# A change to a kernel

A Trainium2 kernel in raw Bass. Each change is traced through the code before it is run; then its result is given, and at the end why.

## The inputs

From the reference program:

~~~python
kernel_name = 'mk_gnn_resnorm_d2_gnn_r8_830ef0'
~~~

The reference program's inputs, by name, type and shape:

~~~text
x: float32 [6250, 64]
src: int32 [200000]
dst: int32 [200000]
edge_type_5: int32 [200000]
edge_weight: float32 [200000]
edge_weight_n2: float32 [200000]
L0_gnn_W0: float32 [5, 64, 64]
L0_gnn_Al0: float32 [5, 64, 64]
L0_gnn_Ar0: float32 [5, 64, 64]
L0_gnn_W1: float32 [5, 64, 64]
L0_gnn_Al1: float32 [5, 64, 64]
L0_gnn_Ar1: float32 [5, 64, 64]
L0_gnn_Wres: float32 [64, 64]
L0_gnn_bres: float32 [64]
L1_gnn_W: float32 [64, 64]
L1_gnn_b: float32 [64]
L1_gnn_deg_coeff: float32 [2]
L1_gnn_coeff_param: float32 [3]
L1_gnn_scale_param: float32 [1]
~~~

## The kernel

This version passes the check below. Parts that the changes do not touch are left out, as marked.

~~~python
from contextlib import ExitStack, contextmanager
import concourse.bass as bass
from concourse import mybir
F32 = mybir.dt.float32
I32 = mybir.dt.int32
ALU = mybir.AluOpType
ACT = mybir.ActivationFunctionType
AX = mybir.AxisListType
DVE, POOL, SP = mybir.EngineType.DVE, mybir.EngineType.Pool, mybir.EngineType.SP
AE = mybir.EngineType.Activation
P = 128
F = 64
T = 5
# ... lines 14 to 19 left out
NT = -(-NODES // P)
# ... lines 21 to 24 left out
JT = 14
ROWLEN = JT * P
ET = ROWS * JT
# ... lines 28 to 32 left out
STRIP = P
# ... lines 34 to 37 left out
RB = 4
HT = JT // 2
SPG = 4
G0 = 42
R1 = (GROUPS - G0) * SPG
# ... lines 43 to 46 left out
BT = 8
# ... lines 48 to 52 left out
A_IDX, A_W, A_BASE, A_REL, A_LO, A_KEY = range(6)
A_DST, A_SRC = A_REL, A_LO
NA = 6
TINY = 1e-30
def take(eng, sem, n=1):
    eng.wait_ge(sem, n).then_inc(sem, -n)
def build(nc, A, out):
    ctx = ExitStack()
    with ctx:
        scopes = []
        def sem(name, keep=False):
            if keep or not scopes:
# ... lines 65 to 69 left out
        def scope():
# ... lines 71 to 73 left out
            sems = sorted(scopes.pop(), key=lambda s: s.num)
# ... lines 75 to 90 left out
        edge = sb("edge", [P, NA, ET + RB * JT])
# ... lines 92 to 110 left out
        tab_l = [nc.dram_tensor(f"messages{l}", [NPAD * T, F], F32) for l in range(2)]
# ... lines 112 to 126 left out
        with scope() as s1, nc.Block() as block:
# ... lines 128 to 133 left out
            off_f = sb("off_f", [P, 2, JT], F32, s1)
# ... lines 135 to 156 left out
            def _(sp):
# ... lines 158 to 160 left out
                for dst, src in ((raw_s, A["src"]), (raw_d, A["dst"]), (raw_t, A["edge_type_5"]),
                                 (row[:, A_W, :], A["edge_weight"]), (row[:, A_BASE, :], A["edge_weight_n2"])):
# ... lines 163 to 177 left out
            def _(pool):
# ... lines 179 to 181 left out
                pool.memset(edge[:, :, ET:ET + RB * JT], 0.0).then_inc(s_idm, 1)
# ... lines 183 to 192 left out
                pool.iota(iota_p[:, :], [[0, 1]], base=NPAD, channel_multiplier=1,
                          allow_small_or_imprecise_dtypes=True).then_inc(s_id, 1)
                pool.iota(iota_f[:, :], [[1, NT * TWIN]], base=0, channel_multiplier=0,
                          allow_small_or_imprecise_dtypes=True).then_inc(s_id, 1)
            @block.scalar
            def _(act):
# ... lines 199 to 210 left out
                for l in range(2):
                    act.wait_ge(s_wt, l + 1)
                    act.activation(wt[l][:, :, :], ps_w[l][0:F, 0:T * F].rearrange("k (t n) -> k t n", t=T), ACT.Copy).then_inc(s_wtc, 1)
                act.wait_ge(s_csm, 1)
                act.activation(csm[:, 0:3], csm[:, 0:3], ACT.Exp, accum_out=csm[:, 3:4]).then_inc(a, 1)
                act.activation(csm[:, 5:6], csm[:, 4:5], ACT.Exp, scale=-1.0).then_inc(a, 1)
                act.wait_ge(a, 2)
                act.activation(csm[:, 6:7], csm[:, 5:6], ACT.Ln, bias=1.0).then_inc(a, 1)
                def copy(i, q):
                    act.activation(xs[q][:, :].rearrange("p (c f) -> p c f", f=F), x_sb[:, bass.ds(i * CH, CH), :], ACT.Copy).then_inc(s_xs, 1)
                def keep(i, q):
                    take(act, s_xturned)
                    for k, m in ((0, 4), (1, CH - 4)):
                        last = act.activation(feat[:, bass.ds(i * (CH * P) + k * 4 * P, m * P)], ps_turn[q][0:F, k * 512:k * 512 + m * P], ACT.Copy)
                    last.then_inc(s_xkept, 1)
                act.wait_ge(s_x, 32)
                chunks(act, copy, keep)
                act.wait_ge(s_xkept, NCH)
                act.wait_ge(s_z, 1)
                act.activation(lg[0:ROWS, :], lg[0:ROWS, :], ACT.Exp, scale=-1.0).then_inc(a, 1)
# ... lines 231 to 233 left out
                for q in range(2):
                    act.sem_inc(s_turn_free[q], 1)
                with act.Fori(0, JT // 2) as i:
                    for q in range(2):
                        take(act, s_turn_free[q])
                        act.activation(turn[0:ROWS, q, :, :], row[0:ROWS, :, bass.ds(i * (2 * P) + q * P, P)], ACT.Copy).then_inc(s_turn_in[q], 1)
            @block.vector
            def _(dve):
# ... lines 242 to 251 left out
                dve.memset(row[tail_row:ROWS, A_W, :], 0.0).then_inc(s_pad, 1)
# ... lines 253 to 285 left out
                dve.tensor_copy(off_i[R, :].rearrange("p (b k) -> p b k", b=2)[:, :, 0:HT], off_f[R, 0, :].rearrange("p (b k) -> p b k", b=2)).then_inc(s_off, 1)
# ... lines 287 to 289 left out
                link(dve.tensor_tensor(key.rearrange("p (j q) -> p j q", q=P), raw_d[R, :].rearrange("p (j q) -> p j q", q=P),
                                       off_f[R, 1, :].rearrange("p (j o) -> p j o", o=1).to_broadcast([ROWS, JT, P]), ALU.subtract))
# ... lines 292 to 307 left out
                link(dve.tensor_tensor(base, base, row[R, A_W, :], ALU.mult))
# ... lines 309 to 317 left out
                for q in range(2):
                    dve.sem_inc(s_turned_free[q], 1)
                with dve.Fori(0, JT // 2) as i:
                    for q in range(2):
                        take(dve, s_turned[q])
                        dve.sem_inc(s_turn_free[q], 1)
                        for h in range(2):
                            last = dve.tensor_copy(edge.ap().rearrange("p a (r j) -> p a r j", j=JT)[:, 3 * h:3 * h + 3, 0:ROWS, bass.ds(2 * i + q, 1)].rearrange("p a r j -> p a (r j)"),
# ... lines 326 to 328 left out
            def _(pe):
# ... lines 330 to 352 left out
                with pe.Fori(0, JT // 2) as i:
# ... lines 354 to 360 left out
        def table_phase(layer):
# ... lines 362 to 364 left out
            with scope() as s2, nc.Block() as block:
# ... lines 366 to 383 left out
                def _(dve):
                    def inputs(i, q):
                        x = feat[:, bass.ds(i * (CH * P), CH * P)]
# ... lines 387 to 419 left out
                def _(sp):
                    rows = tab_l[layer].ap().rearrange("(i p t) f -> p i (t f)", p=P, t=T)
                    def store(i, q):
                        take(sp, s_msg)
                        sp.sem_inc(s_prod_free, 1)
                        sp.dma_start(rows[:, bass.ds(i * CH, CH), :], msg[q][:, :, :]).then_inc(s_out[q], 16)
                    for q in range(2):
                        sp.sem_inc(s_out[q], 16)
# ... lines 428 to 440 left out
                def _(act):
# ... lines 442 to 445 left out
                    def products(i, q):
                        take(act, s_prod_free)
                        for c in range(CH):
                            take(act, s_h)
                            if layer:
                                act.activation(skip[:, bass.ds(i * CH + c, 1), :].rearrange("p c f -> p (c f)"), ps_h[c][:, T * F + natt:ncol], ACT.Copy)
                            act.activation(prod[q][:, c, :], ps_h[c][:, 0:T * F + natt], ACT.Copy).then_inc(s_prod if c == CH - 1 else s_h_free, 1)
                        take(act, s_lk)
                        act.sem_inc(s_h_free, 1)
                        if layer == 0:
                            act.activation(lk[q][:, :, :], lk[q][:, :, :], ACT.Sigmoid).then_inc(s_att, 1)
                        else:
                            act.activation(lk[q][:, :, :], lk[q][:, :, :], ACT.Exp, scale=-1.0).then_inc(s_att, 1)
                    act.sem_inc(s_h_free, CH)
                    act.sem_inc(s_prod_free, 2)
                    chunks(act, inputs, products)
        def general_edges(n):
            with scope() as s5, nc.Block() as block:
# ... lines 464 to 468 left out
                s_pad, s_rows, s_f, s_z, s_zd = (sem(f"g_{k}{n}") for k in ("pad", "rows", "f", "z", "zd"))
                s_in, s_out, s_back = (sem(f"g_{k}{n}") for k in ("in", "out", "back"))
                @block.vector
                def _(dve):
# ... lines 473 to 478 left out
                    with dve.Fori(0, JT) as i:
                        take(dve, s_out)
                        for k, arr in enumerate((A_SRC, A_DST)):
                            last = dve.tensor_copy(edge.ap().rearrange("p a (r j) -> p a r j", j=JT)[:, arr, 0:ROWS, bass.ds(i, 1)].rearrange("p r j -> p (r j)"),
# ... lines 483 to 485 left out
                def _(act):
                    act.wait_ge(s_f, 1)
                    act.sem_inc(s_back, 1)
                    with act.Fori(0, JT) as i:
                        take(act, s_back)
                        act.activation(turn[0:ROWS, :, :], rowf[0:ROWS, :, bass.ds(i * P, P)], ACT.Copy).then_inc(s_in, 1)
                @block.tensor
                def _(pe):
                    with pe.Fori(0, JT) as i:
# ... lines 495 to 511 left out
        def edge_phase(n, tabs, width, key, tables):
            ng = len(tabs)
            with scope() as s3, nc.Block() as block:
                idx = sb(f"idx{n}", [P, 2, ng, BT], I32, s3)
                keyf = sb(f"keyf{n}", [P, 2, BT], F32, s3)
                rows = sb(f"rows{n}", [P, 2, ng, BT, width], F32, s3)
# ... lines 518 to 526 left out
                s_idx = [sem(f"s_idx{n}{q}") for q in range(2)]
                s_idx_free = [sem(f"s_idx_free{n}{q}") for q in range(2)]
                s_got = [sem(f"s_got{n}{q}", True) for q in range(2)]
                s_rows_free = [sem(f"s_rows_free{n}{q}") for q in range(2)]
                s_key, s_wm, s_sum = sem(f"s_key{n}"), sem(f"s_wm{n}"), sem(f"s_sum{n}")
# ... lines 532 to 537 left out
                def _(pool):
                    def gather(q, first=False):
                        take(pool, s_idx[q])
                        if not first:
                            take(pool, s_rows_free[q])
                        for g in range(ng):
                            for k in range(BT):
                                pool.indirect_dma_start(rows[:, q, g, k, :], None, tabs[g][0].ap(),
                                                        bass.IndirectOffsetOnAxis(ap=idx[:, q, g, k:k + 1], axis=0)).then_inc(s_got[q], 16)
                    def scatter(q, done=None):
                        take(pool, s_out)
                        for k in range(BT):
                            if done is not None:
                                pool.wait_ge(s_add[k], done).then_inc(s_out_free[1 - q], 1)
                            pool.indirect_dma_start(tables[k].ap(), bass.IndirectOffsetOnAxis(ap=sidx[:, q, k:k + 1], axis=0),
# ... lines 553 to 568 left out
                def _(act):
                    for q in range(2):
                        act.sem_inc(s_idx_free[q], 1)
                    with act.Fori(0, NB // 2) as i:
                        for q in range(2):
                            take(act, s_idx_free[q])
                            for g in range(ng):
                                last = act.activation(idx[:, q, g, :], edge[:, tabs[g][1], bass.ds(i * (2 * BT) + q * BT, BT)], ACT.Copy)
                            last.then_inc(s_idx[q], 1)
                            act.activation(keyf[:, q, :], edge[:, key, bass.ds(i * (2 * BT) + q * BT, BT)], ACT.Copy).then_inc(s_keyf, 1)
                @block.tensor
                def _(pe):
                    pe.sem_inc(s_key_free, 1)
                    with pe.Fori(0, NB // 2) as i:
                        for q in range(2):
# ... lines 584 to 589 left out
                            take(pe, s_wm)
# ... lines 591 to 594 left out
                def _(dve):
# ... lines 596 to 598 left out
                    for q in range(2):
                        dve.sem_inc(s_out_free[q], BT)
                    with dve.Fori(0, NB // 2) as i:
                        for q in range(2):
                            at = i * (2 * BT) + q * BT
                            take(dve, s_key)
                            kq = keyf[:, q, :].rearrange("p (k o) -> p k o", o=1).to_broadcast([P, BT, P])
                            link(dve.tensor_tensor(same[:, :, :], ps_key[:, :].rearrange("p (k c) -> p k c", k=BT), kq, ALU.is_equal))
                            dve.sem_inc(s_key_free, 1)
                            low = lower[:, :].rearrange("p (o c) -> p o c", o=1).to_broadcast([P, BT, P])
                            link(dve.tensor_tensor(before[:, :, :], same[:, :, :], low, ALU.mult))
                            link(dve.tensor_reduce(dup[:, 0, :], before[:, :, :], AX.X, ALU.max))
                            spare = iota_p[:, 0:1].to_broadcast([P, BT])
                            link(dve.tensor_tensor(dup[:, 1, :], spare, keyf[:, q, :], ALU.subtract))
                            link(dve.tensor_tensor(dup[:, 2, :], dup[:, 1, :], dup[:, 0, :], ALU.mult))
                            take(dve, s_out_free[q], BT)
                            link(dve.tensor_tensor(sidx[:, q, :], dup[:, 2, :], keyf[:, q, :], ALU.add))
                            dve.wait_ge(s_got[q], i * (16 * BT * ng) + 16 * BT * ng).then_inc(s_idx_free[q], 1)
                            if n < 2:
                                wq = edge[:, A_W, bass.ds(at, BT)].rearrange("p (k o) -> p k o", o=1).to_broadcast([P, BT, F])
                                dve.tensor_tensor(wmsg[:, :, :], rows[:, q, 0, :, :], wq, ALU.mult).then_inc(s_wm, 1)
                            else:
                                link(dve.tensor_tensor(wmsg[:, :, :], rows[:, q, 0, :, 0:F], rows[:, q, 1, :, 0:F], ALU.mult))
                                link(dve.tensor_reduce(sc[:, 0, :], wmsg[:, :, :], AX.X, ALU.add))
                                link(dve.tensor_tensor(sc[:, 1, :], rows[:, q, 0, :, F], rows[:, q, 1, :, F], ALU.mult))
                                link(dve.tensor_scalar(sc[:, 1, :], sc[:, 1, :], EPS_SIM, None, ALU.max))
                                link(dve.reciprocal(sc[:, 2, :], sc[:, 1, :]))
                                link(dve.tensor_tensor(sc[:, 0, :], sc[:, 0, :], sc[:, 2, :], ALU.mult))
                                link(dve.tensor_scalar(sc[:, 3, :], sc[:, 0, :], 0.0, coeff[:, 0:1], ALU.max, ALU.mult))
                                link(dve.tensor_scalar(sc[:, 4, :], sc[:, 0, :], 0.0, coeff[:, 1:2], ALU.min, ALU.mult))
                                link(dve.tensor_tensor(sc[:, 3, :], sc[:, 3, :], sc[:, 4, :], ALU.add))
                                link(dve.tensor_tensor(sc[:, 5, :], sc[:, 3, :], edge[:, A_BASE, bass.ds(at, BT)], ALU.mult))
                                cq = sc[:, 5, :].rearrange("p (k o) -> p k o", o=1).to_broadcast([P, BT, F])
                                dve.tensor_tensor(wmsg[:, :, :], rows[:, q, 1, :, 0:F], cq, ALU.mult).then_inc(s_wm, 1)
                            take(dve, s_sum)
                            dve.sem_inc(s_rows_free[q], 1)
                            dve.tensor_copy(outm[:, q, :, :], ps_sum[:, :].rearrange("p (k f) -> p k f", k=BT)).then_inc(s_out, 1)
        def general_sums(n):
            with scope() as s6, nc.Block() as block:
                buf = [sb(f"gbuf{n}{k}", [P, NT, F], F32, s6) for k in range(2)]
                s_load, s_used, v = [sem(f"s_load{n}{k}") for k in range(2)], sem(f"s_used{n}"), sem(f"v_sums{n}")
                @block.sync
                def _(sp):
                    for k in range(BT):
                        if k >= 2:
                            sp.wait_ge(s_used, k - 1)
                        sp.dma_start(buf[k % 2][:, :, :], sums[n][k].ap()[0:NPAD, :].rearrange("(i p) f -> p i f", p=P)).then_inc(s_load[k % 2], 16)
                @block.vector
                def _(dve):
                    for k in range(BT):
                        dve.wait_ge(s_load[k % 2], 16 * (k // 2 + 1))
                        if k:
                            dve.wait_ge(s_used, k)
                            dve.tensor_tensor(acc[:, :, :], acc[:, :, :], buf[k % 2][:, :, :], ALU.add).then_inc(s_used, 1)
                        else:
                            dve.tensor_copy(acc[:, :, :], buf[0][:, :, :]).then_inc(s_used, 1)
                for other in (block.scalar, block.tensor, block.gpsimd):
                    other(lambda eng: eng.sem_inc(v, 1))
        def general_path(n):
            general_edges(n)
            tabs = [(tab_l[n], A_IDX)] if n < 2 else [(tab_g, A_SRC), (tab_g, A_DST)]
            edge_phase(n, tabs, F if n < 2 else F + 1, A_DST if n < 2 else A_SRC, sums[n])
            general_sums(n)
        def fast_path(l):
            rows_it, sept_it = ((16, 24), (8, 8))[l]
            sept0, slot0 = ((0, 0), (G0 * SPG, G0 + 1))[l]
            tile0 = sept0 * HT
            tiles_it = sept_it * HT
            begin = [u * tiles_it // rows_it for u in range(rows_it + 1)]
            starts = {begin[u]: u for u in range(rows_it)}
            ends = {begin[u + 1] - 1: u for u in range(rows_it)}
            with scope() as s8, nc.Block() as block:
                KB = 4
                AHEAD = KB - 1
                strip = [sb(f"strip{l}{k}", [P, NT, STRIP], F32, s8) for k in range(2)]
                turned = [sb(f"turned{l}{k}", [P, 4 * P], F32, s8) for k in range(2)]
                idx = sb(f"fidx{l}", [P, RB, JT], I32, s8)
                rows = sb(f"frows{l}", [P, RB, JT, F], F32, s8)
                hot = sb(f"hot{l}", [P, 2, JT, WIN], F32, s8)
                hot_lo = sb(f"hot_lo{l}", [P, 2, HT, P], F32, s8)
                hot_key = sb(f"hot_key{l}", [P, KB, NT * TWIN], F32, s8)
                zcol = sb(f"zcol{l}", [P, 1], F32, s8)
                ps_sum = psum(f"fps_sum{l}", [P, 512], s8)
                ps_iota = psum(f"fps_iota{l}", [P, 512], s8)
                ps_b = [psum(f"fps_b{l}{k}", [P, 512], s8) for k in range(KB)]
# ... lines 684 to 690 stand in the diff
                s_t, s_t_free, s_piece = (fs(n) for n in ("t", "t_free", "piece"))
                v, v_agg, s_zc, s_iota = fs("v"), fs("v_agg"), fs("zc"), fs("iota")
                PIECES = [list(range(k, min(k + 4, NT))) for k in range(0, NT, 4)]
                PER = [PIECES[0:4], PIECES[4:8], PIECES[8:12], PIECES[12:13]]
                def side(k, piece):
                    return (piece[0] // 4 + (1 - k) * len(PIECES)) % 2
                @block.gpsimd
                def _(pool):
                    for q in range(RB):
                        pool.sem_inc(s_rows_free[q], 1)
                    with pool.Fori(0, LOOPS) as i:
                        for u in range(rows_it):
                            q = u % RB
                            take(pool, s_idx[q])
                            take(pool, s_rows_free[q])
                            for k in range(JT):
                                pool.indirect_dma_start(rows[:, q, k, :], None, tab_l[l].ap(),
                                                        bass.IndirectOffsetOnAxis(ap=idx[:, q, k:k + 1], axis=0)).then_inc(s_got[q], 16)
                @block.scalar
                def _(act):
                    def zero(part, n):
                        return act.activation(part, zcol[:, 0:1].rearrange("p (a b) -> p a b", a=1).to_broadcast([P, n, STRIP]), ACT.Copy)
                    def pieces(k, u):
                        for piece in PER[u]:
                            a, b = piece[0], piece[-1] + 1
                            j = side(k, piece)
                            take(act, s_t)
                            take(act, s_stored[j], 16)
                            act.activation(turned[j][:, 0:(b - a) * P], ps_t[j][:, 0:(b - a) * P], ACT.Copy).then_inc(s_t_free, 1)
                            zero(strip[k][:, a:b, :], b - a).then_inc(s_piece, 1)
                    def indices(u, row):
                        act.activation(idx[:, u % RB, :], edge[:, A_IDX, bass.ds(row * JT, JT)], ACT.Copy).then_inc(s_idx[u % RB], 1)
                    for u in range(RB):
                        indices(u, u)
                    for j in range(2):
                        act.sem_inc(s_stored[j], 16)
                    act.wait_ge(s_zc, 1)
                    zero(strip[0][:, :, :], NT).then_inc(s_zeroed[0], 1)
                    zero(strip[1][:, :, :], NT).then_inc(s_full[1], 1)
                    with act.Fori(0, LOOPS) as i:
                        for s in range(sept_it):
                            pieces(1 - s // SPG % 2, s % SPG)
# ... lines 733 to 740 stand in the diff
                        take(act, s_stored[j], 16)
                @block.sync
                def _(sp):
                    def store(slot, k):
                        for n, piece in enumerate(PIECES):
                            take(sp, s_piece)
                            if n == len(PIECES) - 1:
                                sp.sem_inc(s_zeroed[k], 1)
                            a, b = piece[0], piece[-1] + 1
                            j = side(k, piece)
                            sp.dma_start(adj.ap()[bass.ds(slot, 1), :, a * P:b * P].rearrange("o w n -> (o w) n"), turned[j][:, 0:(b - a) * P]).then_inc(s_stored[j], 16)
                    with sp.Fori(0, LOOPS) as i:
                        for j in range(sept_it // SPG):
                            store(i * (sept_it // SPG) + (j + slot0), 1 - j % 2)
                    store(LOOPS * (sept_it // SPG) + slot0, 1)
                @block.tensor
                def _(pe):
                    def turn(k, piece):
                        if piece[0] == 0:
                            take(pe, s_full[k])
                        take(pe, s_t_free)
                        for n, hi in enumerate(piece):
                            last = pe.transpose(ps_t[side(k, piece)][:, n * P:(n + 1) * P], strip[k][:, hi, :], ident[:, :])
                        last.then_inc(s_t, 1)
                    def sum_row(u):
                        take(pe, s_wm)
                        for k in range(JT):
                            last = pe.matmul(ps_sum[0:F, 0:WIN], rows[:, u % RB, k, :], hot[:, u % 2, k, :], start=(k == 0), stop=(k == JT - 1))
                        last.then_inc(s_agg, 1)
                    pe.sem_inc(s_t_free, 2)
                    with pe.Fori(0, LOOPS) as i:
                        for s in range(sept_it):
                            todo = list(PER[s % SPG])
                            for k in range(HT):
                                n = s * HT + k
                                take(pe, s_key)
                                pe.matmul(ps_b[n % KB][:, 0:NT * TWIN], hot_lo[:, s % 2, k, :], hot_key[:, n % KB, :], start=True, stop=True).then_inc(s_b, 1)
                                if starts.get(n, 0) > 0:
                                    sum_row(starts[n] - 1)
                                if todo and (k % 2 == 1 or k == HT - 1):
                                    turn(1 - s // SPG % 2, todo.pop(0))
                        sum_row(rows_it - 1)
                    for u in range(4):
                        for piece in PER[u]:
                            turn(1, piece)
                @block.vector
                def _(dve):
                    dve.memset(zcol[:, :], 0.0).then_inc(s_zc, 1)
                    dve.tensor_copy(ps_iota[:, 0:P], iota_f[:, 0:P]).then_inc(s_iota, 1)
                    dve.wait_ge(s_iota, 1)
                    dve.memset(feat[:, :], 0.0).then_inc(v_agg, 1)
                    dve.sem_inc(v, 1)
                    windows = {}
                    def per_edge(array, at, n, width):
                        return edge[:, array, bass.ds(at, n)].rearrange("p (k o) -> p k o", o=1).to_broadcast([P, n, width])
                    def one_hot(out_ap, array, at, n, width):
                        return dve.tensor_tensor(out_ap, ps_iota[:, 0:width].rearrange("p (o c) -> p o c", o=1).to_broadcast([P, n, width]),
                                                 per_edge(array, at, n, width), ALU.is_equal)
                    def key(i, n):
                        at = i * tiles_it + (n + tile0)
                        dve.tensor_scalar(hot_key[:, n % KB, :], iota_f[:, :], edge[:, A_KEY, bass.ds(at, 1)], edge[:, A_BASE, bass.ds(at, 1)],
                                          ALU.is_equal, ALU.mult).then_inc(s_key, 1)
                    def add_sums(u):
                        take(dve, s_agg)
                        dve.sem_inc(s_rows_free[u % RB], 1)
                        take(dve, v_agg)
                        part = feat[:, bass.ds(windows[u], WIN)]
                        dve.tensor_tensor(part, part, ps_sum[0:F, 0:WIN], ALU.add).then_inc(v_agg, 1)
                    one_hot(hot_lo[:, 0, :, :], A_LO, tile0, HT, P)
                    for n in range(AHEAD):
                        key(0, n)
                    with dve.Fori(0, LOOPS) as i:
                        for s in range(sept_it):
                            _, offv = nc.values_load_multi_w_load_instructions(offs[0:1, bass.ds(i * (sept_it * 8) + (s + sept0) * 8, HT)], engines=[DVE], min_val=0, max_val=STRIP - TWIN, skip_runtime_bounds_check_because="the windows were checked")
                            one_hot(hot_lo[:, (s + 1) % 2, :, :], A_LO, i * tiles_it + ((s + 1) * HT + tile0), HT, P)
                            st = s // SPG % 2
                            if s % SPG == 0:
                                take(dve, s_zeroed[st])
                            for k in range(HT):
                                n = s * HT + k
                                if n in starts:
                                    u = starts[n]
                                    row = i * rows_it + u
                                    _, (windows[u],) = nc.values_load_multi_w_load_instructions(firsts[0:1, bass.ds(2 * row, 1)], engines=[DVE], min_val=0, max_val=NODES - 1, skip_runtime_bounds_check_because="the windows were checked")
                                take(dve, s_b)
                                take(dve, v)
                                part = strip[st][:, :, bass.ds(offv[k], TWIN)]
                                dve.tensor_tensor(part, part, ps_b[n % KB][:, 0:NT * TWIN].rearrange("p (h w) -> p h w", w=TWIN), ALU.add).then_inc(v, 1)
                                key(i, n + AHEAD)
                                if n - 2 in starts:
                                    u = starts[n - 2]
                                    one_hot(hot[:, u % 2, :, :], A_REL, (i * rows_it + u) * JT, JT, WIN)
                                if starts.get(n - 3, 0) > 0:
                                    add_sums(starts[n - 3] - 1)
                                if s % SPG == SPG - 1 and k == HT - 1:
# ... lines 836 to 845 stand in the diff
        def last_rows():
            CB, NA, LAG = 4, 4, 3
            OWN = 6
            first_row, n_rows = R1, ROWS - R1
            before = [0] + READY[:-1]
            units, visits, first_of = [], [], []
            for c in range(NCH):
                first_of.append(len(units))
                for b in range(2 * c + 2):
                    ps = range(before[c] if b < 2 * c else 0, READY[c])
                    visits.append((b, len(units), len(units) + len(ps) - 1))
                    units += [(b, p) for p in ps]
            first_of.append(len(units))
            visit_of = {u: k for k, (b, lo, hi) in enumerate(visits) for u in range(lo, hi + 1)}
            again = {}
            for k, (b, lo, hi) in enumerate(visits):
                again[k] = [j for j in range(k) if visits[j][0] == b]
            STEPS = ["back", "ln", "std", "ln2", "xt0", "xk0", "xt1", "xk1", "wh", "skip", "store", "nrm", "unit", "ut0", "uk0", "ut1", "uk1", "win", "load"]
            needs = [max(0, 16 * (c + 1) + 1 - first_row) if c < NCH - 1 else n_rows for c in range(NCH)]
            plan, shared = [], {}
            chain = [(c, step) for c in range(NCH) for step in STEPS]
            done, todo_u = 0, 0
            def some(n, rows_added):
                nonlocal done, todo_u
                for _ in range(n):
                    for _ in range(2):
                        if done < len(chain) and rows_added >= needs[chain[done][0]]:
                            plan.append(("fin",) + chain[done])
                            done += 1
                    if todo_u < first_of[done // len(STEPS)]:
                        plan.append(("unit", todo_u))
                        todo_u += 1
            plan.append(("hot", 0))
            for r in range(n_rows):
                if r + 1 < n_rows:
                    plan.append(("hot", r + 1))
                some(OWN - 1, r)
                plan.append(("sum", r))
                some(1, r)
                plan.append(("add", r))
            alone = todo_u
            while done < len(chain) or todo_u < len(units):
                some(1, n_rows)
            on_pool = [u for u in range(alone, len(units)) if (u - alone) % 2 == 1]
            plan += [("unit", u) for u in range(len(units), len(units) + LAG + 2)]
            count = {}
            by = [0, 0]
            for u in range(len(units)):
                k = int(u in on_pool)
                by[k] += 1
                count[u] = (k, by[k])
            with ExitStack() as s4, scope() as s12, nc.Block() as block:
                unit_t = sb("unit_t", [P, NGPAD], F32, s4)
                wh_g = sb("wh_g", [P, GROUPS, F], F32, s4)
                unit_g = sb("unit_g", [P, PAIRS, STRIP], F32, s4)
                pos = sb("pos", [P, 2, 2, SB], F32, s4)
                idx = sb("lidx", [P, RB, JT], I32, s4)
                rows = sb("lrows", [P, RB, JT, F], F32, s4)
                hot = sb("lhot", [P, 2, JT, WIN], F32, s4)
                t1 = sb("t1", [P, CH, F], F32, s4)
                t2 = sb("t2", [P, CH, F], F32, s4)
                both = sb("both", [P, CH * P], F32, s4)
                nrm = sb("nrm", [P, NT], F32, s4)
                low = sb("low", [P, 2], F32, s4)
                adj_x = sb("adj_x", [P, 2, SB], F32, s4)
                con_x = sb("con_x", [P, 2, SB], F32, s4)
                spare_e = edge.ap()[:, A_LO:A_KEY + 1, :].rearrange("p a e -> p (a e)")
                spare_a = acc.ap().rearrange("p i f -> p (i f)")
                adj_b = [spare_e[:, k * 2 * SB:(k + 1) * 2 * SB].rearrange("p (g n) -> p g n", g=2) for k in range(NA - 1)] + [adj_x[:, :, :]]
                con = [spare_a[:, k * 2 * SB:(k + 1) * 2 * SB].rearrange("p (g n) -> p g n", g=2) for k in range(CB - 1)] + [con_x[:, :, :]]
                stage_u = both[:, :].rearrange("p (c a f) -> p c a f", c=CH, a=2)
                xt = both[0:F, :]
                out_t = sums_t
                ps_sum = psum("l_sum", [P, 512], s4)
                ps_h = psum("l_h", [P, 512], s4)
                ps_c = [psum(f"l_c{k}", [P, 2, 512], s4) for k in range(2)]
                ps_o = [psum(f"l_o{k}", [P, 512], s4) for k in range(2)]
                def ls(name):
                    return sem(f"l_{name}")
                s_idx, s_idx_free, s_rows_free = ([ls(f"{n}{q}") for q in range(RB)] for n in ("idx", "idx_free", "rows_free"))
                s_got = [sem(f"l_got{q}", True) for q in range(RB)]
                s_hot, s_agg, s_add = (ls(n) for n in ("hot", "agg", "add"))
# ... lines 928 to 933 left out
                s_zero, s_wz, s_tab, s_min, s_minT, v = (ls(n) for n in ("zero", "wz", "tab", "min", "minT", "v"))
# ... lines 935 to 947 left out
                def _(pool):
                    for q in range(RB):
                        pool.sem_inc(s_rows_free[q], 1)
                    with pool.Fori(0, n_rows // RB):
                        for q in range(RB):
                            take(pool, s_idx[q])
                            take(pool, s_rows_free[q])
                            for k in range(JT):
                                pool.indirect_dma_start(rows[:, q, k, :], None, tab_l[1].ap(),
                                                        bass.IndirectOffsetOnAxis(ap=idx[:, q, k:k + 1], axis=0)).then_inc(s_got[q], 16)
# ... lines 958 to 960 left out
                def _(sp):
# ... lines 962 to 970 left out
                    for event in plan:
# ... lines 972 to 976 left out
                        elif event[0] == "fin":
# ... lines 978 to 985 left out
                            elif step == "load":
                                sp.wait_ge(s_tab, 16 * (c + 1))
                                for g in groups_of(c):
                                    at = nc.values_load(firsts[0:1, 4 * g + 1:4 * g + 2], engines=[SP], min_val=0, max_val=NODES - 1, skip_runtime_bounds_check_because="dst is below the number of nodes")
                                    sp.dma_start(wh_g[:, g:g + 1, :], wh_rows.ap()[bass.ds(at, STRIP), :].rearrange("p (o f) -> p o f", o=1)).then_inc(s_whg[c], 16)
                    sp.wait_ge(s_whg[NCH - 1], 16 * len(groups_of(NCH - 1)))
                @block.tensor
                def _(pe):
# ... lines 994 to 1017 left out
                    def sum_row(r):
# ... lines 1019 to 1021 left out
                        pe.wait_ge(s_got[r % RB], (r // RB + 1) * JT * 16).then_inc(s_idx_free[r % RB], 1)
                        for k in range(JT):
                            last = pe.matmul(ps_sum[0:F, 0:WIN], rows[:, r % RB, k, :], hot[:, r % 2, k, :], start=(k == 0), stop=(k == JT - 1))
# ... lines 1025 to 1074 left out
                def _(act):
                    def indices(r):
                        act.activation(idx[:, r % RB, :], edge[:, A_IDX, (first_row + r) * JT:(first_row + r + 1) * JT], ACT.Copy).then_inc(s_idx[r % RB], 1)
                    def unit_kept(c, half):
                        lo, n = HALF[half]
                        at = (c * CH + lo) * P
                        act.activation(unit_t[:, at:at + n * P], ps_h[:, 0:n * P], ACT.Copy).then_inc(s_uk, 1)
                    for r in range(RB):
                        indices(r)
                    for event in plan:
                        if event[0] == "unit":
                            u = event[1]
                            if u < len(units):
                                act.wait_ge(s_c, u + 1)
                                act.activation(pos[:, u % 2, :, :], ps_c[u % 2][:, :, 0:SB], ACT.Relu, scale=coeff[:, 4:5]).then_inc(s_pos, 1)
                        elif event[0] == "add":
                            r = event[1]
                            if r + RB < n_rows:
                                take(act, s_idx_free[r % RB])
                                indices(r + RB)
                        elif event[0] == "fin":
# ... lines 1096 to 1099 left out
                            elif step in ("xk0", "xk1"):
# ... lines 1101 to 1103 left out
                                act.activation(xt[:, lo * P:(lo + n) * P], ps_h[0:F, 0:n * P], ACT.Copy).then_inc(s_xk, 1)
# ... lines 1105 to 1113 left out
                            elif step == "win":
                                act.wait_ge(s_uk, 2 * c + 2)
                                for g in groups_of(c):
                                    h, p = g % 2, g // 2
                                    at = nc.values_load(firsts[0:1, 4 * g + 1:4 * g + 2], engines=[AE], min_val=0, max_val=NODES - 1, skip_runtime_bounds_check_because="dst is below the number of nodes")
                                    act.activation(unit_g[h * F:(h + 1) * F, p, :], unit_t[h * F:(h + 1) * F, bass.ds(at, STRIP)], ACT.Copy).then_inc(s_win, 1)
                @block.vector
                def _(dve):
# ... lines 1122 to 1138 left out
                    def weights(r):
                        if r >= 2:
                            dve.wait_ge(s_agg, r - 1)
                        for j in range(JT):
                            at = (first_row + r) * JT + j
                            last = dve.tensor_scalar(hot[:, r % 2, j, :], iota_f[:, 0:WIN], edge[:, A_REL, at:at + 1], edge[:, A_W, at:at + 1], ALU.is_equal, ALU.mult)
                        last.then_inc(s_hot, 1)
                    def add_sums(r):
# ... lines 1147 to 1149 left out
                        dve.sem_inc(s_rows_free[r % RB], 1)
                        if r:
                            dve.wait_ge(s_add, r)
                        part = feat[:, bass.ds(window, WIN)]
# ... lines 1154 to 1222 left out
        def turn_back(name, cols, k, eye, own=False):
            with scope() as s9, nc.Block() as block:
# ... lines 1225 to 1228 left out
                def _(pool):
                    pool.sem_inc(s_sp, 1)
# ... lines 1231 to 1237 left out
                def _(act):
                    def keep(i, q):
                        take(act, s_out)
                        act.activation(acc[:, bass.ds(i * CH, CH), :], ps[q][:, 0:CH * F].rearrange("p (c f) -> p c f", f=F), ACT.Copy).then_inc(s_free, 1)
                    chunks(act, nothing, keep)
                @block.vector
                def _(dve):
                    def copy(i, q):
                        take(dve, s_free)
                        dve.tensor_copy(stage[q][0:k, :], cols[0:k, bass.ds(i * (CH * P), CH * P)]).then_inc(s_in, 1)
                    dve.sem_inc(s_free, 2)
# ... lines 1249 to 1262 left out
        def turn_in():
            with scope() as s15, nc.Block() as block:
# ... lines 1265 to 1268 left out
                def _(pool):
                    pool.sem_inc(s_sp, 1)
# ... lines 1271 to 1274 left out
                def _(act):
                    with act.Fori(0, NT) as i:
                        take(act, s_out)
                        act.activation(feat[:, bass.ds(i * P, P)], ps[:, :], ACT.Copy).then_inc(s_free, 1)
                @block.vector
                def _(dve):
                    dve.sem_inc(s_free, 1)
                    with dve.Fori(0, NT) as i:
                        take(dve, s_free)
                        dve.tensor_copy(ti[:, :], acc[:, bass.ds(i, 1), :].rearrange("p o f -> p (o f)")).then_inc(s_in, 1)
# ... lines 1285 to 1306 left out
        def normalise():
            with scope() as s11, nc.Block() as block:
              v, s_var, s_std = sem("v_n1"), sem("s_var1"), sem("s_std1")
              s_stage, s_turned, s_xt, s_wh, s_sq, s_nrm, s_pad = (sem(f"n_{k}") for k in ("stage", "turned", "xt", "wh", "sq", "nrm", "pad"))
# ... lines 1311 to 1314 left out
              ps_t = psum("ps_t2", [P, 2, 512], s11)
# ... lines 1316 to 1322 left out
              def _(sp):
                  sp.sem_inc(s_other, 1)
              @block.scalar
              def _(act):
                  def turned(i, q):
                      take(act, s_turned)
                      for k, m in ((0, 4), (1, CH - 4)):
                          last = act.activation(xt[q][0:F, k * 4 * P:(k * 4 + m) * P], ps_t[0:F, k, 0:m * P], ACT.Copy)
# ... lines 1331 to 1333 left out
                  chunks(act, turned, nothing)
# ... lines 1335 to 1337 left out
              def _(pe):
                  def turn(i, q):
                      take(pe, s_stage)
                      for c in range(CH):
                          last = pe.matmul(ps_t[0:F, c // 4, c % 4 * P:(c % 4 + 1) * P], stage[q][:, c * F:(c + 1) * F], ident[:, :], start=True, stop=True)
# ... lines 1343 to 1351 left out
              def _(dve):
# ... lines 1353 to 1355 left out
                  def copy(i, q):
                      dve.tensor_copy(stage[q][:, :].rearrange("p (c f) -> p c f", f=F), x_sb[:, bass.ds(i * CH, CH), :]).then_inc(s_stage, 1)
                  def bias(i, q):
                      take(dve, s_wh)
                      dve.tensor_tensor(skip[:, bass.ds(i * CH, CH), :], ps_h[q][:, 0:CH * F].rearrange("p (c f) -> p c f", f=F),
# ... lines 1361 to 1392 left out
        with nc.Else():
            with scope() as s16, nc.Block() as block:
# ... lines 1395 to 1405 left out
                for other in (block.scalar, block.tensor, block.gpsimd):
                    other(lambda eng: eng.sem_inc(s_o, 1))
            general_path(2)
            with scope() as _, nc.Block() as block:
# ... lines 1410 to 1414 left out
                for other in (block.scalar, block.tensor, block.gpsimd, block.sync):
                    other(lambda eng: eng.sem_inc(s_o, 1))
# ... lines 1417 to 1456 left out
~~~

## The check

Each version is built for the chip and then run in the instruction-level simulator with its race detector on. The run must end, and the outputs must be finite and agree with the reference within bounds. A version can fail by a data race, a semaphore race, a deadlock, NaN or inf, wrong values, a read of memory that it has not written, or a refusal by the build. The simulator fills memory that was never written with NaN and refuses most reads of bytes that still belong to an earlier tile. The race detector takes semaphore waits and drains, with what follows from them, as order. Queue order serves between TensorE's matmuls and transposes, except in the row-tile case below; on another engine it does not order a compute instruction's write after an earlier compute instruction's read, whatever the distance. It also counts as data races, when nothing orders them, two engines on one PSUM bank and 32-partition quadrant, reads included; two matmuls from different row tiles of one tiling mode into one bank and quadrant; and two Pool instructions in which different Q7 cores both read or both write the same 16 partitions, the cores being counted from each operand's start partition. A wait on an engine's compute instruction covers its earlier compute instructions. Most reads of SBUF or PSUM bytes last written under another tensor's name are refused, padding included.

## Change 1, to the kernel above

~~~diff
--- before.py
+++ after.py
@@ -684,7 +684,7 @@
                 ps_t = [psum(f"fps_t{l}{k}", [P, 512], s8) for k in range(2)]
                 def fs(name):
                     return sem(f"f{l}_{name}")
-                s_idx, s_idx_free, s_rows_free = ([fs(f"{n}{q}") for q in range(RB)] for n in ("idx", "idx_free", "rows_free"))
+                s_idx, s_rows_free = ([fs(f"{n}{q}") for q in range(RB)] for n in ("idx", "rows_free"))
                 s_got = [sem(f"f{l}_got{q}", True) for q in range(RB)]
                 s_wm, s_agg, s_key, s_b = (fs(n) for n in ("wm", "agg", "key", "b"))
                 s_full, s_zeroed, s_stored = ([fs(f"{n}{k}") for k in range(2)] for n in ("full", "zeroed", "stored"))
@@ -733,8 +733,11 @@
                             for n in range(s * HT, (s + 1) * HT):
                                 if n in ends:
                                     u = ends[n]
-                                    take(act, s_idx_free[u % RB])
+                                    act.wait_ge(s_got[u % RB], i * (rows_it // RB * JT * 16) + (u // RB + 1) * JT * 16)
                                     indices(u, i * rows_it + (u + RB))
+                                    for k in range(JT):
+                                        last = act.activation(rows[:, u % RB, k, :], rows[:, u % RB, k, :], ACT.Copy, scale=edge[:, A_W, bass.ds((i * rows_it + u) * JT + k, 1)])
+                                    last.then_inc(s_wm, 1)
                     for u in range(4):
                         pieces(1, u)
                     for j in range(2):
@@ -836,10 +839,6 @@
                                     take(dve, v)
                                     dve.sem_inc(s_full[st], 1)
                                     dve.sem_inc(v, 1)
-                                if n in ends:
-                                    u = ends[n]
-                                    dve.wait_ge(s_got[u % RB], i * (rows_it // RB * JT * 16) + (u // RB + 1) * JT * 16).then_inc(s_idx_free[u % RB], 1)
-                                    dve.tensor_tensor(rows[:, u % RB, :, :], rows[:, u % RB, :, :], per_edge(A_W, (i * rows_it + u) * JT, JT, F), ALU.mult).then_inc(s_wm, 1)
                         add_sums(rows_it - 1)
                     take(dve, v_agg)
                     take(dve, v)
~~~

### Trace

1. Hunks in order.
 - Hunk 1 drops the semaphores `s_idx_free[0..3]` from `fast_path`.
 - Hunk 2 (scalar queue) replaces `take(act, s_idx_free[...])` with a wait on `s_got[u % RB]`. After `indices(...)` it adds JT = 14 in-place ACT copies of `rows[:, u % RB, k, :]` with `scale=edge[:, A_W, ...]`; the last increments `s_wm`.
 - Hunk 3 (vector queue) drops the `s_got` wait, the `s_idx_free` increment, and the multiply that incremented `s_wm`.

2. Removed semaphore. `s_idx_free` protected `idx` from being overwritten before its gathers ended. ACT now waits for `i * (rows_it // RB * JT * 16) + (u // RB + 1) * JT * 16`. For l=0, i=0, u=0 that is 224 = 14 gathers of 16; u=4 gives 448; u=15 gives 896; i=1, u=0 gives 896+224 = 1120. The next gather into the slot needs `take(pool, s_idx[q])`, fed only after this wait, so no later increment mixes in. This closes on that `take`.

3. New operands. `rows` is fp32 SBUF [P, F], written by gathers covered by `s_got`. The scale is a [P,1] fp32 SBUF operand, and the Trainium skill (ScalarE: Activation LUTs) allows a per-partition scale pointer. The weight index (i·rows_it+u)·JT+k matches the removed `per_edge(A_W, (i * rows_it + u) * JT, JT, F)`. Reuse of `rows` by Pool is held by `s_rows_free`, raised after `take(dve, s_agg)`. This is legal and closed.

4. Does PE still see `hot` written? `s_wm` no longer comes from DVE, so `take(pe, s_key)` has to be checked as what orders it. `key(i, n + AHEAD)` issues key m at vector step m-3. `hot` for u is written at step starts[u]+2. For l=0, begin is u·168//16: 0, 10, 21, ..., 157, 168. `sum_row(0)` follows key(10), issued at step 7, after step 2. For l=1, begin is 0, 7, ..., 49, 56; `sum_row(7)` follows key(55), issued at step 52, after step 51. Waiting on the key covers the earlier vector write, so `hot` closes.

5. Does PE still wait before overwriting `ps_sum`? `add_sums(u-1)` runs at starts[u]+3, after that step's `key`. For l=0 the last is `add_sums(14)` at step 160, and PE takes key(167), issued at 164: ordered. For l=1 `add_sums(6)` runs at step 52, but key(55) is issued earlier in that same step. PE after n=55 goes to `sum_row(7)`; its remaining wait is `s_wm` from ACT, whose chain reaches back through the gather's `s_rows_free` only to `add_sums(3)`. The read of `ps_sum` in `add_sums(6)` and the matmuls' write are unordered: a race in layer 1, if that phase is reached.

6. Can ACT deliver `s_wm` in time? ACT order per septet s is `pieces(1 - s // SPG % 2, s % SPG)`, then `for n in range(s * HT, (s + 1) * HT)` with the new scaling at `ends`. Layer 0: ends holds 9→0, 20→1, and so on. Tile 9 is in septet 1 (tiles 7..13), so ACT scales row 0 only after the whole of `pieces(1, 1)`.

7. What `pieces(1, 1)` needs: `PER[1]` = `PIECES[4:8]`, four pieces, each with `take(act, s_t)`. The increments come from `turn` on PE, at k = 1, 3, 5 and 6.

8. PE by hand, i=0. Septet 0: no start above 0 for n=0..6; turns at k=1,3,5,6, four `s_t`, all taken by ACT in `pieces(1, 0)`. ACT finds no end in 0..6. Septet 1:
 - k=0, n=7: matmul.
 - k=1, n=8: matmul, first turn, one `s_t`.
 - k=2, n=9: matmul.
 - k=3, n=10: matmul, then `if starts.get(n, 0) > 0` holds (starts[10]=1), so `sum_row(0)` does `take(pe, s_wm)`. This line stands before `turn(...)` at k=3.

9. Is `s_wm` fed otherwise? The vector increment is gone; only `last.then_inc(s_wm, 1)` on ACT is left. ACT has taken one of septet 1's `s_t` and waits for the second, which PE issues only after `sum_row(0)`. PE waits for ACT's scale of row 0, which stands behind pieces 2, 3 and 4. Neither `s_t_free` nor `s_stored` can break this. The former vector queue did not wait on `s_t`, so it could reach its multiply while ACT sat in `pieces`. The cycle is closed.

10. Remaining engines. DVE can process tile 10, then stops at `take(dve, s_b)` for a tile PE never issues, or earlier in `add_sums(0)` at n=13, which needs `s_agg`. Pool stops for lack of freed rows. Nothing feeds ACT or PE.

11. Ranking. The hang occurs in the first pass of layer 0's fast path, at tile 10, on every schedule, since it rests on queue order and counts alone. The `ps_sum` race needs layer 1's fast path, which is never reached. The forecast is a deadlock between PE's `take(pe, s_wm)` and ACT's `take(act, s_t)`.

Verdict before the run: it deadlocks (chance of passing: 3 in 100).

### Result

The version deadlocked.

~~~text
DeadlockException: Deadlock detected!
simulate(): machine quiescent with 5 timeline(s) still parked — deadlock:
  Core 0: PE waits for ACT, ACT waits for PE.
  The program has branches, so an instruction said to be still to come may never run.
  Core 0: PE is stuck at I-4177 (EventSemaphore, just before kernel.py:771): f0_wm (Sem160) is 0 and must be >= 1. ACT I-1624 (Activation, kernel.py:739) would add 1, but comes 42 instructions after I-1497, where ACT is stuck; 15 more instructions would add to it.
  Core 0: ACT is stuck at I-1497 (EventSemaphore, just before kernel.py:719): f0_t (Sem170) is 0 and must be >= 1. PE I-4138 (Matmult, kernel.py:766) adds 1 on each pass of its loop, and PE is stuck in that loop at I-4177; 90 more instructions would add to it.
  Core 0: DVE is stuck at I-5474 (EventSemaphore, just before kernel.py:831): f0_b (Sem163) is 0 and must be >= 1. PE I-4130 (Matmult, kernel.py:780) adds 1 on each pass of its loop, and PE is stuck in that loop at I-4177; 167 more instructions would add to it.
  Core 0: SP is stuck at I-3638 (EventSemaphore, just before kernel.py:754): f0_piece (Sem172) is 0 and must be >= 1. ACT I-1480 (Activation, kernel.py:712) adds 1 on each pass of its loop, and ACT is stuck in that loop at I-1497; 90 more instructions would add to it.
  Core 0: PL is stuck at I-931 (EventSemaphore, just before kernel.py:707): f0_idx0 (Sem148) is 0 and must be >= 1. ACT I-1524 (Activation, kernel.py:722) would add 1, but comes 14 instructions after I-1497, where ACT is stuck; 3 more instructions would add to it.
~~~

## Trying a fix

Steps 6 to 9 found this: PE parked on `f0_wm` is `sum_row(0)`; ACT parked on `f0_t` is inside `pieces`, 42 instructions before its `s_wm` increment. ACT must deal pieces and rows in PE's tile order. Step 5's `ps_sum` race needs `key` issued after `add_sums`.

~~~diff
--- before.py
+++ after.py
@@ -711,6 +711,6 @@
                     def zero(part, n):
                         return act.activation(part, zcol[:, 0:1].rearrange("p (a b) -> p a b", a=1).to_broadcast([P, n, STRIP]), ACT.Copy)
-                    def pieces(k, u):
-                        for piece in PER[u]:
+                    def pieces(k, batch):
+                        for piece in batch:
                             a, b = piece[0], piece[-1] + 1
                             j = side(k, piece)
@@ -730,5 +730,5 @@
                     with act.Fori(0, LOOPS) as i:
                         for s in range(sept_it):
-                            pieces(1 - s // SPG % 2, s % SPG)
+                            todo = list(PER[s % SPG])
                             for n in range(s * HT, (s + 1) * HT):
                                 if n in ends:
@@ -739,6 +739,8 @@
                                         last = act.activation(rows[:, u % RB, k, :], rows[:, u % RB, k, :], ACT.Copy, scale=edge[:, A_W, bass.ds((i * rows_it + u) * JT + k, 1)])
                                     last.then_inc(s_wm, 1)
+                                if todo and (n % HT % 2 == 1 or n % HT == HT - 1):
+                                    pieces(1 - s // SPG % 2, [todo.pop(0)])
                     for u in range(4):
-                        pieces(1, u)
+                        pieces(1, PER[u])
                     for j in range(2):
                         take(act, s_stored[j], 16)
@@ -830,5 +832,4 @@
                                 part = strip[st][:, :, bass.ds(offv[k], TWIN)]
                                 dve.tensor_tensor(part, part, ps_b[n % KB][:, 0:NT * TWIN].rearrange("p (h w) -> p h w", w=TWIN), ALU.add).then_inc(v, 1)
-                                key(i, n + AHEAD)
                                 if n - 2 in starts:
                                     u = starts[n - 2]
@@ -836,4 +837,5 @@
                                 if starts.get(n - 3, 0) > 0:
                                     add_sums(starts[n - 3] - 1)
+                                key(i, n + AHEAD)
                                 if s % SPG == SPG - 1 and k == HT - 1:
                                     take(dve, v)
~~~

ACT scales the row that ends at tile n before that tile's piece, and PE takes `s_wm` at tile n + 1, so the cycle is gone. In layer 1 `key(55)` now follows `add_sums(6)`, which orders `ps_sum` for `sum_row(7)`. `add_sums` adds no cycle, since `take(dve, s_b)` for tile n already follows the sum at tile n - 3. What remains is the per-partition scale with `ACT.Copy`, whose values have not yet been compared. Chance of passing: 84 in 100.

The patched version passed the check.

The run confirms the forecast for the whole patch; it was not run on a chip. It cures the deadlock and keeps the scaling on ACT. The `key` hunk was never tested alone, so the run does not prove the `ps_sum` race or its cure. It adds order: a piece copied at a row's end waits for that row's gathers, and `key` waits behind `add_sums`. The last row of a pass has no tile n + 1: PE takes its `s_wm` after the last tile, in `sum_row(rows_it - 1)`. A semaphore from `add_sums` to `sum_row` would also order `ps_sum`.

## Why change 1 failed

The deciding rule comes from the code: each queue runs its waits in order, and here the two orders cross. Before the change the multiply stood on DVE, which had no wait on `s_t` ahead of it. A chip would hang too: the Trainium skill (Debugging Trainium Hangs) names an unsatisfiable set of semaphore waits as a cause.

The trace in hindsight. The forecast was right. Steps 6 to 9 decided it.
Step 10 has two false phrases. "Pool stops for lack of freed rows": Pool is stuck on `f0_idx0`, since `take(pool, s_idx[q])` precedes `take(pool, s_rows_free[q])`; row 4's index copy sits behind ACT's stop. "or earlier in `add_sums(0)` at n=13": 13 is later than 11, the tile whose `s_b` never comes, so DVE stops at `take(dve, s_b)`, as printed.
The `ps_sum` race of step 5 stands by count, but no run showed it; the deadlock came first. The patched version does not have it: in step 52 of layer 1 `key(55)` is issued after `add_sums(6)`, and PE takes that key before `sum_row(7)`.

To carry over. When work that feeds a semaphore moves to another engine's queue, write out both queues' waits in order for the first trips and check that nothing ahead of the moved work waits, directly or through another queue, for something its consumer issues only after its wait for that semaphore. Also list which ordering the old engine's increment carried, here the read of `ps_sum`.
